# A change to a kernel

A Trainium2 kernel in Tile. Each change is traced through the code before it is run; then its result is given, and at the end why.

## The reference

~~~python
import numpy as np
import jax
import jax.numpy as jnp
def _softmax(x, axis=-1):
    return jax.nn.softmax(x, axis=axis)
def _gelu(x):
    return jax.nn.gelu(x, approximate=True)
def _silu(x):
    return jax.nn.silu(x)
def _sigmoid(x):
    return jax.nn.sigmoid(x)
def _layernorm(x, axis=-1, eps=1e-05):
    m = jnp.mean(x, axis=axis, keepdims=True)
    v = jnp.var(x, axis=axis, keepdims=True)
    return (x - m) / jnp.sqrt(v + eps)
def _scatter_add(tgt, idx, src, axis=0):
    return tgt.at[idx].add(src)
def _segment_sum(src, seg, n):
    return jax.ops.segment_sum(src, seg, n)
kernel_name = 'mk_sandwich_d1_jaxref_r4_d23767'
def setup_inputs(seed: int=0):
    np.random.seed(seed)
    _w = jnp.asarray
    def _L0_attn_setup():
        import jax, jax.numpy as jnp
        import numpy as np
        def log_g(x):
            return jnp.where(x >= 0, jnp.log(jax.nn.relu(x) + 0.5), -jax.nn.softplus(-x))
        key = jax.random.key(seed)
        k1, k2, k3 = jax.random.split(key, 3)
        B, S, D = (4, 1024, 512)
        D_INNER = int(D * 1.5)
        x = jax.random.normal(k1, (B, S, D), dtype=jnp.float32)
        w_hg = jax.random.normal(k2, (D, 2 * D_INNER), dtype=jnp.float32) * D ** (-0.5)
        w_out = jax.random.normal(k3, (D_INNER, D), dtype=jnp.float32) * D_INNER ** (-0.5)
        return {'x': x, 'w_hg': w_hg, 'w_out': w_out}
    _L0_attn_in = _L0_attn_setup()
    def _L0_ffn_setup():
        import jax, jax.numpy as jnp
        import numpy as np
        NUM_EXPERTS = 8
        TOP_K = 2
        EMB = 512
        MLP = 1024
        B, S = (4, 256)
        key = jax.random.key(seed)
        ks = jax.random.split(key, 5)
        scale_x = 1.0
        return {'x': jax.random.normal(ks[0], (B, S, EMB), dtype=jnp.float32), 'gate_kernel': jax.random.normal(ks[1], (EMB, NUM_EXPERTS), dtype=jnp.float32) / np.sqrt(EMB), 'w0_kernel': jax.random.normal(ks[2], (NUM_EXPERTS, EMB, MLP), dtype=jnp.float32) / np.sqrt(EMB), 'w1_kernel': jax.random.normal(ks[3], (NUM_EXPERTS, EMB, MLP), dtype=jnp.float32) / np.sqrt(EMB), 'wo_kernel': jax.random.normal(ks[4], (NUM_EXPERTS, MLP, EMB), dtype=jnp.float32) / np.sqrt(MLP)}
    _L0_ffn_in = _L0_ffn_setup()
    _d = {'L0_attn_x': _L0_attn_in['x'], 'L0_attn_w_hg': _L0_attn_in['w_hg'], 'L0_attn_w_out': _L0_attn_in['w_out'], 'L0_ffn_gate_kernel': _L0_ffn_in['gate_kernel'], 'L0_ffn_w0_kernel': _L0_ffn_in['w0_kernel'], 'L0_ffn_w1_kernel': _L0_ffn_in['w1_kernel'], 'L0_ffn_wo_kernel': _L0_ffn_in['wo_kernel']}
    _x0 = _d['L0_attn_x']
    _d['L0_attn_x'] = jax.random.normal(jax.random.fold_in(jax.random.key(seed), 1), (2, 1024, 512), dtype=_x0.dtype)
    del _x0
    return _d
def reference(L0_attn_x, L0_attn_w_hg, L0_attn_w_out, L0_ffn_gate_kernel, L0_ffn_w0_kernel, L0_ffn_w1_kernel, L0_ffn_wo_kernel):
    def _L0_attn_ref(x, w_hg, w_out):
        import jax, jax.numpy as jnp
        import numpy as np
        def log_g(x):
            return jnp.where(x >= 0, jnp.log(jax.nn.relu(x) + 0.5), -jax.nn.softplus(-x))
        hg = jnp.einsum('bsd,de->bse', x, w_hg)
        hidden, gate = jnp.split(hg, 2, axis=-1)
        log_coeffs = -jax.nn.softplus(gate)
        log_z = -jax.nn.softplus(-gate)
        log_values = log_z + log_g(hidden)
        a_star = jnp.cumsum(log_coeffs, axis=1)
        log_h = a_star + jax.lax.cumlogsumexp(log_values - a_star, axis=1)
        h = jnp.exp(log_h)
        out = jnp.einsum('bse,ed->bsd', h, w_out)
        return out
    def _L0_ffn_ref(x, gate_kernel, w0_kernel, w1_kernel, wo_kernel):
        import jax, jax.numpy as jnp
        import numpy as np
        NUM_EXPERTS = 8
        TOP_K = 2
        EMB = 512
        MLP = 1024
        B, S = (4, 256)
        gate_logits = jnp.einsum('bsd,de->bse', x, gate_kernel)
        top_k_weights, top_k_indices = jax.lax.top_k(gate_logits, TOP_K)
        top_k_weights = jax.nn.softmax(top_k_weights.astype(jnp.float32), axis=-1).astype(x.dtype)
        one_hot = jax.nn.one_hot(top_k_indices, NUM_EXPERTS, dtype=x.dtype)
        combine = jnp.einsum('bsk,bske->bse', top_k_weights, one_hot)
        h0 = jnp.einsum('bsd,edm->bsem', x, w0_kernel)
        h1 = jnp.einsum('bsd,edm->bsem', x, w1_kernel)
        inter = jax.nn.silu(h0) * h1
        out = jnp.einsum('bse,bsem,emd->bsd', combine, inter, wo_kernel)
        return out
    x = L0_attn_x
    x = x + _layernorm(_L0_attn_ref(_layernorm(x, axis=-1), L0_attn_w_hg, L0_attn_w_out), axis=-1)
    x = x + _layernorm(_L0_ffn_ref(_layernorm(x, axis=-1), L0_ffn_gate_kernel, L0_ffn_w0_kernel, L0_ffn_w1_kernel, L0_ffn_wo_kernel), axis=-1)
    return x
_drawn_inputs = setup_inputs
def setup_inputs(seed=0):
    import zlib
    import numpy as np
    out = dict(_drawn_inputs(seed))
    spreads = {}
    factors = {}
    for name, (base, spread) in spreads.items():
        noise = np.random.default_rng([zlib.crc32(name.encode()), seed]).standard_normal(out[name].shape)
        drawn = base * np.exp(spread * noise) if base else spread * noise
        out[name] = jnp.asarray(drawn.astype(out[name].dtype))
    for name, factor in factors.items():
        out[name] = (out[name] * factor).astype(out[name].dtype)
    return out
~~~

## The kernel

This version passes the check below.

~~~python
from contextlib import ExitStack
import concourse.bass as bass
import concourse.tile as tile
from concourse import mybir
from concourse.bass import ts
from concourse.masks import make_identity
from concourse._compat import with_exitstack
F32 = mybir.dt.float32
I32 = mybir.dt.int32
U32 = mybir.dt.uint32
AF = mybir.ActivationFunctionType
ALU = mybir.AluOpType
P = 128
EPS = 1e-5
@with_exitstack
def kernel_body(
    ctx: ExitStack,
    tc: tile.TileContext,
    x: bass.AP,
    w_hg: bass.AP,
    w_out: bass.AP,
    w_gate: bass.AP,
    w0: bass.AP,
    w1: bass.AP,
    wo: bass.AP,
    out: bass.AP,
):
    nc = tc.nc
    B, S, D = x.shape
    DI = w_out.shape[0]
    E = w_gate.shape[1]
    M = w0.shape[2]
    T = B * S
    CH = 512
    NB = T // CH
    BPS = S // CH
    NT = CH // P
    KD = D // P
    KE = DI // P
    KM = M // P
    G = 2
    NG = KM // G
    EG = 2
    NEG = KE // EG
    xf = x.rearrange("b s d -> (b s) d").rearrange("(n t p) d -> n p t d", p=P, t=NT)
    of = out.rearrange("b s d -> (b s) d").rearrange("(n t p) d -> n p t d", p=P, t=NT)
    const = ctx.enter_context(tc.tile_pool(name="const", bufs=1))
    wpool = ctx.enter_context(tc.tile_pool(name="wpool", bufs=NG))
    small = ctx.enter_context(tc.tile_pool(name="small", bufs=3))
    psum = ctx.enter_context(tc.tile_pool(name="psum", bufs=2, space=bass.MemoryType.PSUM))
    ident = const.tile([P, P], F32, tag="ident", name="ident")
    make_identity(nc, ident)
    eps = const.tile([P, 1], F32, tag="eps", name="eps")
    nc.gpsimd.memset(eps, EPS)
    iota_i = const.tile([P, E], I32, tag="iota_i", name="iota_i")
    nc.gpsimd.iota(iota_i, pattern=[[1, E]], base=0, channel_multiplier=0)
    iota = const.tile([P, E], F32, tag="iota", name="iota")
    nc.vector.tensor_copy(iota, iota_i)
    x_sb = [const.tile([P, NT, D], F32, tag=f"x{n}", name=f"x{n}") for n in range(NB)]
    yT = [const.tile([P, KD, CH], F32, tag=f"yT{n}", name=f"yT{n}") for n in range(NB)]
    comb = [const.tile([P, NT, E], F32, tag=f"comb{n}", name=f"comb{n}") for n in range(NB)]
    wg_sb = const.tile([P, KD, E], F32, tag="wg", name="wg_sb")
    def load_expert(e: int):
        t0, t1, t2 = [], [], []
        for g in range(NG):
            a = wpool.tile([P, KD, G * P], F32, tag="w0", name=f"w0_{e}_{g}")
            b = wpool.tile([P, KD, G * P], F32, tag="w1", name=f"w1_{e}_{g}")
            nc.sync.dma_start(a, w0[e, :, ts(g, G * P)].rearrange("(k p) m -> p k m", p=P))
            nc.sync.dma_start(b, w1[e, :, ts(g, G * P)].rearrange("(k p) m -> p k m", p=P))
            t0.append(a)
            t1.append(b)
        for g in range(NG):
            c = wpool.tile([P, G, D], F32, tag="wo", name=f"wo_{e}_{g}")
            nc.sync.dma_start(c, wo[e, ts(g, G * P), :].rearrange("(k p) d -> p k d", p=P))
            t2.append(c)
        return t0, t1, t2
    def ln_stats(tiles, name: str):
        mv = small.tile([P, NT, 2], F32, tag="mv", name=f"mv_{name}")
        for t, src in enumerate(tiles):
            st = small.tile([P, 6], F32, tag="bnst", name=f"bnst_{name}_{t}")
            nc.vector.bn_stats(st, src)
            nc.vector.bn_aggr(mv[:, t, :], st)
        rstd = small.tile([P, NT], F32, tag="rstd", name=f"rstd_{name}")
        nc.scalar.activation(rstd, mv[:, :, 1], AF.Sqrt, bias=eps)
        nc.vector.reciprocal(rstd, rstd)
        return mv, rstd
    with tc.tile_pool(name="win", bufs=1) as win, tc.tile_pool(name="wk", bufs=2) as wk:
        whg_sb = [win.tile([P, 2, KD, EG * P], F32, tag=f"whg{g}", name=f"whg{g}") for g in range(NEG)]
        wout_sb = win.tile([P, KE, D], F32, tag="wout", name="wout_sb")
        nc.sync.dma_start(x_sb[0], xf[0])
        for g in range(NEG):
            for half in range(2):
                (nc.sync, nc.scalar)[half].dma_start(
                    whg_sb[g][:, half],
                    w_hg[:, half * DI + g * EG * P : half * DI + (g + 1) * EG * P].rearrange(
                        "(k p) e -> p k e", p=P
                    ),
                )
        for n in range(1, NB):
            nc.sync.dma_start(x_sb[n], xf[n])
        nc.sync.dma_start(wout_sb, w_out.rearrange("(k p) d -> p k d", p=P))
        nc.sync.dma_start(wg_sb, w_gate.rearrange("(k p) e -> p k e", p=P))
        expert = load_expert(0)
        def normed_transposed(n: int, mv, rstd, dst, what: str):
            for t in range(NT):
                xn = wk.tile([P, D], F32, tag="xn", name=f"xn_{what}_{n}_{t}")
                nc.vector.tensor_scalar(
                    xn, x_sb[n][:, t, :], mv[:, t, 0:1], rstd[:, t : t + 1], ALU.subtract, ALU.mult
                )
                pt = psum.tile([P, KD, P], F32, tag="tp", name=f"pt_{what}_{n}_{t}")
                for k in range(KD):
                    nc.tensor.transpose(pt[:, k, :], xn[:, ts(k, P)], ident)
                nc.vector.tensor_copy(dst[:, :, ts(t, P)], pt)
        h_sb = {}
        def scan_block(n: int):
            mv, rstd = ln_stats([x_sb[n][:, t, :] for t in range(NT)], f"in_{n}")
            xT = wk.tile([P, KD, CH], F32, tag="xT", name=f"xT_{n}")
            normed_transposed(n, mv, rstd, xT, "in")
            h = wk.tile([P, KE, CH], F32, tag="h", name=f"h_{n}")
            h_sb[n] = h
            for ec in range(KE):
                ph = psum.tile([P, CH], F32, tag="pa", name=f"ph_{n}_{ec}")
                pg = psum.tile([P, CH], F32, tag="pb", name=f"pg_{n}_{ec}")
                for half, pp in ((1, pg), (0, ph)):
                    for k in range(KD):
                        nc.tensor.matmul(
                            pp,
                            whg_sb[ec // EG][:, half, k, ts(ec % EG, P)],
                            xT[:, k, :],
                            start=(k == 0),
                            stop=(k == KD - 1),
                        )
                z = wk.tile([P, CH], F32, tag="z", name=f"z_{n}_{ec}")
                c = wk.tile([P, CH], F32, tag="c", name=f"c_{n}_{ec}")
                s = wk.tile([P, CH], F32, tag="s", name=f"s_{n}_{ec}")
                nc.scalar.activation(z, pg, AF.Sigmoid)
                nc.scalar.activation(c, pg, AF.Sigmoid, scale=-1.0)
                nc.scalar.activation(s, ph, AF.Sigmoid)
                nc.vector.scalar_tensor_tensor(s, ph, 0.5, s, ALU.add, ALU.max)
                nc.vector.tensor_mul(z, z, s)
                first = n % BPS == 0
                nc.vector.tensor_tensor_scan(
                    h[:, ec, :],
                    c,
                    z,
                    0.0 if first else h_sb[n - 1][:, ec, CH - 1 : CH],
                    ALU.mult,
                    ALU.add,
                )
        def out_block(n: int):
            h = h_sb[n]
            for t in range(NT):
                po = psum.tile([P, D], F32, tag="po", name=f"pgru_{n}_{t}")
                for ec in range(KE):
                    nc.tensor.matmul(
                        po, h[:, ec, ts(t, P)], wout_sb[:, ec, :], start=(ec == 0), stop=(ec == KE - 1)
                    )
                st = small.tile([P, 6], F32, tag="bnst", name=f"bnst_gru_{n}_{t}")
                mv = small.tile([P, 2], F32, tag="mv1", name=f"mv_gru_{n}_{t}")
                rstd = small.tile([P, 1], F32, tag="rstd1", name=f"rstd_gru_{n}_{t}")
                nc.vector.bn_stats(st, po)
                nc.vector.bn_aggr(mv, st)
                nc.scalar.activation(rstd, mv[:, 1:2], AF.Sqrt, bias=eps)
                nc.vector.reciprocal(rstd, rstd)
                xn = wk.tile([P, D], F32, tag="xn", name=f"xn_gru_{n}_{t}")
                nc.vector.tensor_scalar(xn, po, mv[:, 0:1], rstd, ALU.subtract, ALU.mult)
                nc.vector.tensor_add(x_sb[n][:, t, :], x_sb[n][:, t, :], xn)
            mv, rstd = ln_stats([x_sb[n][:, t, :] for t in range(NT)], f"mid_{n}")
            normed_transposed(n, mv, rstd, yT[n], "mid")
            lg = small.tile([P, NT, E], F32, tag="lg", name=f"lg_{n}")
            mx = small.tile([P, NT, 8], F32, tag="mx", name=f"mx_{n}")
            ix = small.tile([P, NT, 8], U32, tag="ix", name=f"ix_{n}")
            for t in range(NT):
                pl = psum.tile([P, E], F32, tag="tp", name=f"pl_{n}_{t}")
                for k in range(KD):
                    nc.tensor.matmul(
                        pl, yT[n][:, k, ts(t, P)], wg_sb[:, k, :], start=(k == 0), stop=(k == KD - 1)
                    )
                nc.vector.tensor_copy(lg[:, t, :], pl)
                nc.vector.max(mx[:, t, :], lg[:, t, :])
                nc.vector.max_index(ix[:, t, :], mx[:, t, :], lg[:, t, :])
            fx = small.tile([P, NT, 2], F32, tag="fx", name=f"fx_{n}")
            nc.vector.tensor_copy(fx, ix[:, :, 0:2])
            df = small.tile([P, NT], F32, tag="df", name=f"df_{n}")
            nc.vector.tensor_sub(df, mx[:, :, 0], mx[:, :, 1])
            tw = small.tile([P, 2, NT], F32, tag="tw", name=f"tw_{n}")
            nc.scalar.activation(tw[:, 0, :], df, AF.Sigmoid)
            nc.scalar.activation(tw[:, 1, :], df, AF.Sigmoid, scale=-1.0)
            for t in range(NT):
                o2 = small.tile([P, E], F32, tag="o2", name=f"o2_{n}_{t}")
                nc.vector.tensor_scalar(
                    comb[n][:, t, :], iota, fx[:, t, 0:1], tw[:, 0, t : t + 1], ALU.is_equal, ALU.mult
                )
                nc.vector.tensor_scalar(o2, iota, fx[:, t, 1:2], tw[:, 1, t : t + 1], ALU.is_equal, ALU.mult)
                nc.vector.tensor_add(comb[n][:, t, :], comb[n][:, t, :], o2)
        scan_block(0)
        for n in range(1, NB):
            scan_block(n)
            out_block(n - 1)
        out_block(NB - 1)
    with tc.tile_pool(name="accp", bufs=1) as accp, tc.tile_pool(name="fk", bufs=2) as fk:
        acc = [accp.tile([P, NT, D], F32, tag=f"acc{n}", name=f"acc{n}") for n in range(NB)]
        def finish(n: int):
            mv, rstd = ln_stats([acc[n][:, t, :] for t in range(NT)], f"out_{n}")
            for t in range(NT):
                a = acc[n][:, t, :]
                nc.vector.tensor_scalar(a, a, mv[:, t, 0:1], rstd[:, t : t + 1], ALU.subtract, ALU.mult)
                nc.vector.tensor_add(a, a, x_sb[n][:, t, :])
                nc.sync.dma_start(of[n][:, t, :], a)
        for e in range(E):
            t0, t1, t2 = expert if e == 0 else load_expert(e)
            for n in range(NB):
                inter = []
                for m in range(KM):
                    p0 = psum.tile([P, CH], F32, tag="pa", name=f"p0_{e}_{n}_{m}")
                    p1 = psum.tile([P, CH], F32, tag="pb", name=f"p1_{e}_{n}_{m}")
                    for pp, w in ((p0, t0), (p1, t1)):
                        for k in range(KD):
                            nc.tensor.matmul(
                                pp,
                                w[m // G][:, k, ts(m % G, P)],
                                yT[n][:, k, :],
                                start=(k == 0),
                                stop=(k == KD - 1),
                            )
                    si = fk.tile([P, CH], F32, tag="si", name=f"si_{e}_{n}_{m}")
                    nc.scalar.activation(si, p0, AF.Silu)
                    it = fk.tile([P, CH], F32, tag="it", name=f"it_{e}_{n}_{m}", bufs=KM + 2)
                    nc.vector.tensor_mul(it, si, p1)
                    inter.append(it)
                for t in range(NT):
                    po = psum.tile([P, D], F32, tag="po", name=f"po_{e}_{n}_{t}")
                    for m in range(KM):
                        nc.tensor.matmul(
                            po,
                            inter[m][:, ts(t, P)],
                            t2[m // G][:, m % G, :],
                            start=(m == 0),
                            stop=(m == KM - 1),
                        )
                    a = acc[n][:, t, :]
                    cw = comb[n][:, t, e : e + 1]
                    if e == 0:
                        nc.vector.tensor_scalar(a, po, cw, None, ALU.mult)
                    else:
                        nc.vector.scalar_tensor_tensor(a, po, cw, a, ALU.mult, ALU.add)
                if e == E - 1:
                    finish(n)
_INS = [
    "L0_attn_x",
    "L0_attn_w_hg",
    "L0_attn_w_out",
    "L0_ffn_gate_kernel",
    "L0_ffn_w0_kernel",
    "L0_ffn_w1_kernel",
    "L0_ffn_wo_kernel",
]
_OUTS = [((2, 1024, 512), "float32")]
def kernel(**inputs):
    import numpy as _np
    import concourse.bacc as _bacc
    import concourse.tile as _tile
    from concourse import mybir as _mybir
    from concourse.bass_utils import run_bass_kernel_spmd as _run
    nc = _bacc.Bacc("TRN2", target_bir_lowering=False, num_devices=1)
    arrays, args = {}, []
    for name in _INS:
        a = _np.ascontiguousarray(inputs[name])
        arrays[f"in_{name}_dram"] = a
        args.append(nc.dram_tensor(f"in_{name}_dram", a.shape, _mybir.dt.from_np(a.dtype), kind="ExternalInput").ap())
    for i, (shape, dtype) in enumerate(_OUTS):
        dt = _mybir.dt.from_np(_np.dtype(dtype))
        args.append(nc.dram_tensor(f"out_{i}_dram", shape, dt, kind="ExternalOutput").ap())
    with _tile.TileContext(nc) as tc:
        kernel_body(tc, *args)
    r = _run(nc, [arrays], core_ids=[0])
    got = tuple(r.results[0][f"out_{i}_dram"] for i in range(len(_OUTS)))
    return got[0]
~~~

## The check

Each version is built for the chip and then run in the instruction-level simulator with its race detector on. The run must end, and the outputs must be finite and agree with the reference within bounds. A version can fail by a data race, a semaphore race, a deadlock, NaN or inf, wrong values, a read of memory that it has not written, or a refusal by the build. The simulator fills memory that was never written with NaN and refuses most reads of bytes that still belong to an earlier tile. Tile gives a tile its slot at its first write; tiles of one tag take their slots in the order in which the code first writes them, while other ready work may be reordered; a deadlock over slots is found when the kernel is built. The race detector takes semaphore waits and drains, with what follows from them, as order. Queue order serves between TensorE's matmuls and transposes, except in the row-tile case below; on another engine it does not order a compute instruction's write after an earlier compute instruction's read, whatever the distance. It also counts as data races, when nothing orders them, two engines on one PSUM bank and 32-partition quadrant, reads included; two matmuls from different row tiles of one tiling mode into one bank and quadrant; and two Pool instructions in which different Q7 cores both read or both write the same 16 partitions, the cores being counted from each operand's start partition. A wait on an engine's compute instruction covers its earlier compute instructions. Most reads of SBUF or PSUM bytes last written under another tensor's name are refused, padding included.

## Change 1, to the kernel above

~~~diff
--- before.py
+++ after.py
@@ -10,6 +10,8 @@
 U32 = mybir.dt.uint32
 AF = mybir.ActivationFunctionType
 ALU = mybir.AluOpType
+AX = mybir.AxisListType
+ET = mybir.EngineType
 P = 128
 EPS = 1e-5
 @with_exitstack
@@ -35,45 +37,66 @@
     NB = T // CH
     BPS = S // CH
     NT = CH // P
+    TT = T // P
     KD = D // P
     KE = DI // P
     KM = M // P
-    G = 2
-    NG = KM // G
     EG = 2
     NEG = KE // EG
+    HM = 512
+    NH = M // HM
+    KH = HM // P
+    NI = (2 * T + E * (P - 1)) // P
     xf = x.rearrange("b s d -> (b s) d").rearrange("(n t p) d -> n p t d", p=P, t=NT)
     of = out.rearrange("b s d -> (b s) d").rearrange("(n t p) d -> n p t d", p=P, t=NT)
+    xs = nc.dram_tensor("xs_scratch", (E * T, D), F32, kind="Internal").ap()
+    ys = nc.dram_tensor("ys_scratch", (NI * P, D), F32, kind="Internal").ap()
     const = ctx.enter_context(tc.tile_pool(name="const", bufs=1))
-    wpool = ctx.enter_context(tc.tile_pool(name="wpool", bufs=NG))
     small = ctx.enter_context(tc.tile_pool(name="small", bufs=3))
     psum = ctx.enter_context(tc.tile_pool(name="psum", bufs=2, space=bass.MemoryType.PSUM))
     ident = const.tile([P, P], F32, tag="ident", name="ident")
     make_identity(nc, ident)
+    ones = const.tile([P, P], F32, tag="ones", name="ones")
+    nc.gpsimd.memset(ones, 1.0)
+    before = const.tile([P, P], F32, tag="before", name="before")
+    nc.gpsimd.affine_select(
+        before, ones, pattern=[[1, P]], compare_op=ALU.is_gt, fill=0.0, base=0, channel_multiplier=-1
+    )
     eps = const.tile([P, 1], F32, tag="eps", name="eps")
     nc.gpsimd.memset(eps, EPS)
-    iota_i = const.tile([P, E], I32, tag="iota_i", name="iota_i")
-    nc.gpsimd.iota(iota_i, pattern=[[1, E]], base=0, channel_multiplier=0)
-    iota = const.tile([P, E], F32, tag="iota", name="iota")
-    nc.vector.tensor_copy(iota, iota_i)
+    def iota_f(shape, pattern, name: str):
+        i = const.tile(shape, I32, tag=f"{name}_i", name=f"{name}_i")
+        nc.gpsimd.iota(i, pattern=pattern, base=0, channel_multiplier=0)
+        f = const.tile(shape, F32, tag=name, name=name)
+        nc.vector.tensor_copy(f, i)
+        return f
+    iota = iota_f([P, NT, E], [[0, NT], [1, E]], "iota")
+    first_row = iota_f([P, NT, E], [[0, NT], [T, E]], "first_row")
+    thresholds = iota_f([P, E, TT], [[0, E], [P, TT]], "thresholds")
+    item_no = iota_f([P, NI, E], [[1, NI], [0, E]], "item_no")
     x_sb = [const.tile([P, NT, D], F32, tag=f"x{n}", name=f"x{n}") for n in range(NB)]
-    yT = [const.tile([P, KD, CH], F32, tag=f"yT{n}", name=f"yT{n}") for n in range(NB)]
-    comb = [const.tile([P, NT, E], F32, tag=f"comb{n}", name=f"comb{n}") for n in range(NB)]
     wg_sb = const.tile([P, KD, E], F32, tag="wg", name="wg_sb")
-    def load_expert(e: int):
-        t0, t1, t2 = [], [], []
-        for g in range(NG):
-            a = wpool.tile([P, KD, G * P], F32, tag="w0", name=f"w0_{e}_{g}")
-            b = wpool.tile([P, KD, G * P], F32, tag="w1", name=f"w1_{e}_{g}")
-            nc.sync.dma_start(a, w0[e, :, ts(g, G * P)].rearrange("(k p) m -> p k m", p=P))
-            nc.sync.dma_start(b, w1[e, :, ts(g, G * P)].rearrange("(k p) m -> p k m", p=P))
-            t0.append(a)
-            t1.append(b)
-        for g in range(NG):
-            c = wpool.tile([P, G, D], F32, tag="wo", name=f"wo_{e}_{g}")
-            nc.sync.dma_start(c, wo[e, ts(g, G * P), :].rearrange("(k p) d -> p k d", p=P))
-            t2.append(c)
-        return t0, t1, t2
+    hot = [const.tile([P, TT, E], F32, tag=f"hot{c}", name=f"hot{c}") for c in range(2)]
+    tw = const.tile([P, 2, TT], F32, tag="tw", name="tw")
+    row = const.tile([P, 2, TT], F32, tag="row", name="row")
+    row_i = const.tile([P, 2, TT], I32, tag="row_i", name="row_i")
+    taken = const.tile([P, E], F32, tag="taken", name="taken")
+    nc.gpsimd.memset(taken, 0.0)
+    def weight_tiles(pool, i: int):
+        a = [pool.tile([P, KD, HM], F32, tag=f"w0_{i}_{g}", name=f"w0_{i}_{g}") for g in range(NH)]
+        b = [pool.tile([P, KD, HM], F32, tag=f"w1_{i}_{g}", name=f"w1_{i}_{g}") for g in range(NH)]
+        c = [pool.tile([P, KH, D], F32, tag=f"wo_{i}_{g}", name=f"wo_{i}_{g}") for g in range(NH)]
+        return a, b, c
+    def load_weights(tiles, e):
+        a, b, c = tiles
+        for g in range(NH):
+            for t, w in ((a[g], w0), (b[g], w1)):
+                nc.sync.dma_start(
+                    t, w[e, :, ts(g, HM)].rearrange("o (k p) m -> p (o k) m", p=P)
+                )
+        for g in range(NH):
+            nc.sync.dma_start(c[g], wo[e, ts(g, HM), :].rearrange("o (k p) d -> p (o k) d", p=P))
+    weights = [weight_tiles(const, 0), None]
     def ln_stats(tiles, name: str):
         mv = small.tile([P, NT, 2], F32, tag="mv", name=f"mv_{name}")
         for t, src in enumerate(tiles):
@@ -100,10 +123,11 @@
             nc.sync.dma_start(x_sb[n], xf[n])
         nc.sync.dma_start(wout_sb, w_out.rearrange("(k p) d -> p k d", p=P))
         nc.sync.dma_start(wg_sb, w_gate.rearrange("(k p) e -> p k e", p=P))
-        expert = load_expert(0)
+        load_weights(weights[0], slice(0, 1))
         def normed_transposed(n: int, mv, rstd, dst, what: str):
-            for t in range(NT):
-                xn = wk.tile([P, D], F32, tag="xn", name=f"xn_{what}_{n}_{t}")
+            kept = []
+            for t in range(NT):
+                xn = wk.tile([P, D], F32, tag=f"xn_{what}", name=f"xn_{what}_{n}_{t}", bufs=(2, NT)[what == "mid"])
                 nc.vector.tensor_scalar(
                     xn, x_sb[n][:, t, :], mv[:, t, 0:1], rstd[:, t : t + 1], ALU.subtract, ALU.mult
                 )
@@ -111,10 +135,12 @@
                 for k in range(KD):
                     nc.tensor.transpose(pt[:, k, :], xn[:, ts(k, P)], ident)
                 nc.vector.tensor_copy(dst[:, :, ts(t, P)], pt)
+                kept.append(xn)
+            return kept
         h_sb = {}
         def scan_block(n: int):
             mv, rstd = ln_stats([x_sb[n][:, t, :] for t in range(NT)], f"in_{n}")
-            xT = wk.tile([P, KD, CH], F32, tag="xT", name=f"xT_{n}")
+            xT = wk.tile([P, KD, CH], F32, tag="xT", name=f"xT_{n}", bufs=1)
             normed_transposed(n, mv, rstd, xT, "in")
             h = wk.tile([P, KE, CH], F32, tag="h", name=f"h_{n}")
             h_sb[n] = h
@@ -162,11 +188,12 @@
                 nc.vector.bn_aggr(mv, st)
                 nc.scalar.activation(rstd, mv[:, 1:2], AF.Sqrt, bias=eps)
                 nc.vector.reciprocal(rstd, rstd)
-                xn = wk.tile([P, D], F32, tag="xn", name=f"xn_gru_{n}_{t}")
+                xn = wk.tile([P, D], F32, tag="xn_gru", name=f"xn_gru_{n}_{t}")
                 nc.vector.tensor_scalar(xn, po, mv[:, 0:1], rstd, ALU.subtract, ALU.mult)
                 nc.vector.tensor_add(x_sb[n][:, t, :], x_sb[n][:, t, :], xn)
             mv, rstd = ln_stats([x_sb[n][:, t, :] for t in range(NT)], f"mid_{n}")
-            normed_transposed(n, mv, rstd, yT[n], "mid")
+            yT = wk.tile([P, KD, CH], F32, tag="yT", name=f"yT_{n}", bufs=1)
+            y = normed_transposed(n, mv, rstd, yT, "mid")
             lg = small.tile([P, NT, E], F32, tag="lg", name=f"lg_{n}")
             mx = small.tile([P, NT, 8], F32, tag="mx", name=f"mx_{n}")
             ix = small.tile([P, NT, 8], U32, tag="ix", name=f"ix_{n}")
@@ -174,7 +201,7 @@
                 pl = psum.tile([P, E], F32, tag="tp", name=f"pl_{n}_{t}")
                 for k in range(KD):
                     nc.tensor.matmul(
-                        pl, yT[n][:, k, ts(t, P)], wg_sb[:, k, :], start=(k == 0), stop=(k == KD - 1)
+                        pl, yT[:, k, ts(t, P)], wg_sb[:, k, :], start=(k == 0), stop=(k == KD - 1)
                     )
                 nc.vector.tensor_copy(lg[:, t, :], pl)
                 nc.vector.max(mx[:, t, :], lg[:, t, :])
@@ -183,69 +210,168 @@
             nc.vector.tensor_copy(fx, ix[:, :, 0:2])
             df = small.tile([P, NT], F32, tag="df", name=f"df_{n}")
             nc.vector.tensor_sub(df, mx[:, :, 0], mx[:, :, 1])
-            tw = small.tile([P, 2, NT], F32, tag="tw", name=f"tw_{n}")
-            nc.scalar.activation(tw[:, 0, :], df, AF.Sigmoid)
-            nc.scalar.activation(tw[:, 1, :], df, AF.Sigmoid, scale=-1.0)
-            for t in range(NT):
-                o2 = small.tile([P, E], F32, tag="o2", name=f"o2_{n}_{t}")
-                nc.vector.tensor_scalar(
-                    comb[n][:, t, :], iota, fx[:, t, 0:1], tw[:, 0, t : t + 1], ALU.is_equal, ALU.mult
-                )
-                nc.vector.tensor_scalar(o2, iota, fx[:, t, 1:2], tw[:, 1, t : t + 1], ALU.is_equal, ALU.mult)
-                nc.vector.tensor_add(comb[n][:, t, :], comb[n][:, t, :], o2)
+            mine = slice(n * NT, (n + 1) * NT)
+            nc.scalar.activation(tw[:, 0, mine], df, AF.Sigmoid)
+            nc.scalar.activation(tw[:, 1, mine], df, AF.Sigmoid, scale=-1.0)
+            for c in range(2):
+                nc.vector.tensor_tensor(
+                    hot[c][:, mine, :], iota, fx[:, :, c : c + 1].to_broadcast([P, NT, E]), ALU.is_equal
+                )
+            both = small.tile([P, NT, E], F32, tag="both", name=f"both_{n}")
+            nc.vector.tensor_add(both, hot[0][:, mine, :], hot[1][:, mine, :])
+            pr = psum.tile([P, NT, E], F32, tag="tp", name=f"pr_{n}")
+            for t in range(NT):
+                sofar = small.tile([P, E], F32, tag="sofar", name=f"sofar_{n}_{t}", bufs=NT + 1)
+                nc.vector.tensor_copy(sofar, taken)
+                nc.tensor.matmul(pr[:, t, :], before, both[:, t, :], start=True, stop=False)
+                nc.tensor.matmul(pr[:, t, :], ones, sofar, start=False, stop=True)
+                nc.vector.tensor_add(taken, taken, both[:, t, :])
+            rank = small.tile([P, NT, E], F32, tag="rank", name=f"rank_{n}")
+            nc.vector.tensor_add(rank, pr, first_row)
+            for c in range(2):
+                pick = small.tile([P, NT, E], F32, tag="pick", name=f"pick_{n}_{c}")
+                nc.vector.tensor_mul(pick, rank, hot[c][:, mine, :])
+                nc.vector.tensor_reduce(row[:, c, mine], pick, AX.X, ALU.add)
+            nc.vector.tensor_copy(row_i[:, :, mine], row[:, :, mine])
+            for t in range(NT):
+                for c in range(2):
+                    nc.gpsimd.indirect_dma_start(
+                        xs,
+                        bass.IndirectOffsetOnAxis(ap=row_i[:, c, n * NT + t : n * NT + t + 1], axis=0),
+                        y[t],
+                        None,
+                    )
         scan_block(0)
         for n in range(1, NB):
             scan_block(n)
             out_block(n - 1)
         out_block(NB - 1)
-    with tc.tile_pool(name="accp", bufs=1) as accp, tc.tile_pool(name="fk", bufs=2) as fk:
-        acc = [accp.tile([P, NT, D], F32, tag=f"acc{n}", name=f"acc{n}") for n in range(NB)]
-        def finish(n: int):
-            mv, rstd = ln_stats([acc[n][:, t, :] for t in range(NT)], f"out_{n}")
-            for t in range(NT):
-                a = acc[n][:, t, :]
+        pc = psum.tile([P, E], F32, tag="tp", name="pc")
+        nc.tensor.matmul(pc, ones, taken, start=True, stop=True)
+        full = small.tile([P, E, TT], F32, tag="full", name="full", bufs=1)
+        nc.vector.tensor_tensor(full, pc.unsqueeze(2).to_broadcast([P, E, TT]), thresholds, ALU.is_gt)
+        count = small.tile([P, E], F32, tag="count", name="count", bufs=1)
+        nc.vector.tensor_reduce(count, full, AX.X, ALU.add)
+        nc.vector.tensor_scalar(count[:, 0:1], count[:, 0:1], 1.0, None, ALU.max)
+        end = small.tile([P, E], F32, tag="end", name="end", bufs=1)
+        nc.vector.tensor_tensor_scan(end, ones[:, 0:E], count, 0.0, ALU.mult, ALU.add)
+        shift = const.tile([P, E + 1], F32, tag="shift", name="shift")
+        nc.vector.memset(shift, 0.0)
+        nc.vector.tensor_sub(shift[:, 0:E], end, count)
+        nc.vector.scalar_tensor_tensor(
+            shift[:, 0:E], shift[:, 0:E], float(P), first_row[:, 0, :], ALU.mult, ALU.subtract
+        )
+        step = small.tile([P, E], F32, tag="step", name="step", bufs=1)
+        nc.vector.tensor_sub(step, shift[:, 0:E], shift[:, 1 : E + 1])
+        later = small.tile([P, NI, E], F32, tag="later", name="later", bufs=1)
+        nc.vector.tensor_tensor(later, end.unsqueeze(1).to_broadcast([P, NI, E]), item_no, ALU.is_gt)
+        table = small.tile([P, 2, NI], F32, tag="table", name="table", bufs=1)
+        nc.vector.tensor_reduce(table[:, 0, :], later, AX.X, ALU.add)
+        nc.vector.tensor_scalar(table[:, 0, :], table[:, 0, :], -1.0, float(E), ALU.mult, ALU.add)
+        nc.vector.tensor_scalar(table[:, 0, :], table[:, 0, :], float(E - 1), None, ALU.min)
+        nc.vector.tensor_mul(later, later, step.unsqueeze(1).to_broadcast([P, NI, E]))
+        nc.vector.tensor_reduce(table[:, 1, :], later, AX.X, ALU.add)
+        nc.vector.scalar_tensor_tensor(
+            table[:, 1, :], item_no[:, :, 0], float(P), table[:, 1, :], ALU.mult, ALU.subtract
+        )
+        table_i = const.tile([P, 2, NI], I32, tag="table_i", name="table_i")
+        nc.vector.tensor_copy(table_i, table)
+    where_i = const.tile([P, 2, TT], I32, tag="where_i", name="where_i")
+    for c in range(2):
+        pick = small.tile([P, TT, E], F32, tag="pick2", name=f"pick2_{c}")
+        nc.vector.tensor_mul(pick, hot[c], shift[:, 0:E].unsqueeze(1).to_broadcast([P, TT, E]))
+        at = small.tile([P, TT], F32, tag="at", name=f"at_{c}")
+        nc.vector.tensor_reduce(at, pick, AX.X, ALU.add)
+        nc.vector.tensor_add(at, at, row[:, c, :])
+        nc.vector.tensor_copy(where_i[:, c, :], at)
+    with tc.tile_pool(name="wpool", bufs=1) as wpool, tc.tile_pool(name="fk", bufs=2) as fk:
+        weights[1] = weight_tiles(wpool, 1)
+        xT = {}
+        def fetch(j: int):
+            at = nc.values_load(
+                table_i[0:1, 1, j : j + 1], engines=[ET.Activation], min_val=0, max_val=E * T - P
+            )
+            xi = fk.tile([P, D], F32, tag="xi", name=f"xi_{j}")
+            nc.scalar.dma_start(xi, xs[bass.ds(at, P), :])
+            if j > 0:
+                e = nc.values_load(table_i[0:1, 0, j : j + 1], engines=[ET.SP], min_val=0, max_val=E - 1)
+                load_weights(weights[j % 2], bass.ds(e, 1))
+            return xi
+        def turned(j: int, xi):
+            pt = psum.tile([P, KD, P], F32, tag="tp", name=f"pt_x_{j}")
+            for k in range(KD):
+                nc.tensor.transpose(pt[:, k, :], xi[:, ts(k, P)], ident)
+            t = fk.tile([P, KD, P], F32, tag="xTi", name=f"xTi_{j}")
+            nc.vector.tensor_copy(t, pt)
+            xT[j] = t
+        def up(j: int):
+            a, b, _ = weights[j % 2]
+            halves = []
+            for g in range(NH):
+                p0 = psum.tile([P, HM], F32, tag="pa", name=f"p0_{j}_{g}")
+                p1 = psum.tile([P, HM], F32, tag="pb", name=f"p1_{j}_{g}")
+                for pp, w in ((p0, a[g]), (p1, b[g])):
+                    for k in range(KD):
+                        nc.tensor.matmul(
+                            pp, xT[j][:, k, :], w[:, k, :], start=(k == 0), stop=(k == KD - 1)
+                        )
+                si = fk.tile([P, HM], F32, tag="si", name=f"si_{j}_{g}")
+                nc.scalar.activation(si, p0, AF.Silu)
+                it = fk.tile([P, HM], F32, tag="it", name=f"it_{j}_{g}", bufs=4)
+                nc.vector.tensor_mul(it, si, p1)
+                halves.append(it)
+            return halves
+        def down(j: int, halves):
+            c = weights[j % 2][2]
+            po = psum.tile([P, D], F32, tag="po", name=f"po_{j}")
+            for g in range(NH):
+                pt = psum.tile([P, KH, P], F32, tag="tp", name=f"pt_h_{j}_{g}")
+                for k in range(KH):
+                    nc.tensor.transpose(pt[:, k, :], halves[g][:, ts(k, P)], ident)
+                hT = fk.tile([P, KH, P], F32, tag="hT", name=f"hT_{j}_{g}", bufs=4)
+                nc.scalar.copy(hT, pt)
+                for k in range(KH):
+                    nc.tensor.matmul(
+                        po,
+                        hT[:, k, :],
+                        c[g][:, k, :],
+                        start=(g == 0 and k == 0),
+                        stop=(g == NH - 1 and k == KH - 1),
+                    )
+            yo = fk.tile([P, D], F32, tag="yo", name=f"yo_{j}")
+            nc.vector.tensor_copy(yo, po)
+            nc.scalar.dma_start(ys[ts(j, P), :], yo)
+        turned(0, fetch(0))
+        xi = fetch(1)
+        for j in range(NI):
+            halves = up(j)
+            if j + 1 < NI:
+                turned(j + 1, xi)
+            down(j, halves)
+            if j + 2 < NI:
+                xi = fetch(j + 2)
+        for n in range(NB):
+            acc = []
+            for t in range(NT):
+                g = n * NT + t
+                got = []
+                for c in range(2):
+                    yc = fk.tile([P, D], F32, tag=f"y{c}", name=f"y{c}_{g}", bufs=NT + 1)
+                    nc.gpsimd.indirect_dma_start(
+                        yc, None, ys, bass.IndirectOffsetOnAxis(ap=where_i[:, c, g : g + 1], axis=0)
+                    )
+                    got.append(yc)
+                nc.vector.tensor_scalar(got[0], got[0], tw[:, 0, g : g + 1], None, ALU.mult)
+                nc.vector.scalar_tensor_tensor(
+                    got[0], got[1], tw[:, 1, g : g + 1], got[0], ALU.mult, ALU.add
+                )
+                acc.append(got[0])
+            mv, rstd = ln_stats(acc, f"out_{n}")
+            for t in range(NT):
+                a = acc[t]
                 nc.vector.tensor_scalar(a, a, mv[:, t, 0:1], rstd[:, t : t + 1], ALU.subtract, ALU.mult)
                 nc.vector.tensor_add(a, a, x_sb[n][:, t, :])
                 nc.sync.dma_start(of[n][:, t, :], a)
-        for e in range(E):
-            t0, t1, t2 = expert if e == 0 else load_expert(e)
-            for n in range(NB):
-                inter = []
-                for m in range(KM):
-                    p0 = psum.tile([P, CH], F32, tag="pa", name=f"p0_{e}_{n}_{m}")
-                    p1 = psum.tile([P, CH], F32, tag="pb", name=f"p1_{e}_{n}_{m}")
-                    for pp, w in ((p0, t0), (p1, t1)):
-                        for k in range(KD):
-                            nc.tensor.matmul(
-                                pp,
-                                w[m // G][:, k, ts(m % G, P)],
-                                yT[n][:, k, :],
-                                start=(k == 0),
-                                stop=(k == KD - 1),
-                            )
-                    si = fk.tile([P, CH], F32, tag="si", name=f"si_{e}_{n}_{m}")
-                    nc.scalar.activation(si, p0, AF.Silu)
-                    it = fk.tile([P, CH], F32, tag="it", name=f"it_{e}_{n}_{m}", bufs=KM + 2)
-                    nc.vector.tensor_mul(it, si, p1)
-                    inter.append(it)
-                for t in range(NT):
-                    po = psum.tile([P, D], F32, tag="po", name=f"po_{e}_{n}_{t}")
-                    for m in range(KM):
-                        nc.tensor.matmul(
-                            po,
-                            inter[m][:, ts(t, P)],
-                            t2[m // G][:, m % G, :],
-                            start=(m == 0),
-                            stop=(m == KM - 1),
-                        )
-                    a = acc[n][:, t, :]
-                    cw = comb[n][:, t, e : e + 1]
-                    if e == 0:
-                        nc.vector.tensor_scalar(a, po, cw, None, ALU.mult)
-                    else:
-                        nc.vector.scalar_tensor_tensor(a, po, cw, a, ALU.mult, ALU.add)
-                if e == E - 1:
-                    finish(n)
 _INS = [
     "L0_attn_x",
     "L0_attn_w_hg",
~~~

### Trace

1. The diff, hunk by hunk.
 - Header: names `AX`, `ET`.
 - Constants: `TT`=16, `HM`=512, `NH`=2, `KH`=4, `NI`=(4096+1016)//128=39. DRAM scratch `xs` is (16384, 512) and `ys` is (4992, 512). New const tiles are `ones`, `before`, four iotas, `hot`, `tw`, `row`, `row_i`, `taken`, and weight set 0. `yT`, `comb` and the weight pool go.
 - `load_weights(weights[0], slice(0, 1))` replaces `load_expert(0)`.
 - `normed_transposed`: tag `xn` splits by use, and the `mid` tiles (4 bufs) are returned.
 - `scan_block`: `xT` drops to one slot. `out_block`: tag `xn_gru`, and `yT` moves to `wk` with one slot.
 - Routing: `hot`, `both`, `pr` (PSUM tag `tp`), `taken`, `rank`, `row_i`, and scatters into `xs`.
 - After the blocks: `pc`, `count`, `end`, `shift`, `table_i`, `where_i`.
 - Expert phase: `fetch`, `turned`, `up`, `down` over 39 items, then gathers from `ys`.

2. Space. In the const pool, x is 32 KiB, weight set 0 is 6 x 8 = 48 KiB, and the rest is about 7 KiB. In the first phase `win` is 24 + 12 KiB. `wk` is xn_in 4, xn_mid 8, xn_gru 4, xT 8, yT 8, h 24 and z/c/s 12, which is 68 KiB. That is about 191 KiB plus a few KiB of `small`, against about 208 KiB usable by the Trainium skill's SBUF page. The second phase (48 KiB of `wpool`, 52 KiB of `fk`) is smaller. PSUM keeps tags tp, pa, pb, po at two banks each, which is 8. It fits.

3. Does `pr` keep earlier columns when four groups share one bank? For t=0 the lines are `matmul(pr[:, t, :], before, ..., start=True)` and then `ones, sofar, start=False`. For t=1, `start=True` clears the bits of the bank, but not its data. Each group is closed before the next starts, so columns 0 to 7 keep their sum. The PSUM page of the Trainium skill states that only bits are cleared. Closed.

4. Is the rank right? `before[p, i]` is 1 where i - p > 0, so the matmul counts earlier tokens of the tile. `ones` with `sofar` adds all earlier tiles. `taken` is zeroed by `memset(taken, 0.0)` before its first copy. `first_row` is e*2048. A token's row is therefore e*2048 plus its rank inside expert e. All values stay below 16384, so fp32 is exact, and `row_i` is in range for `xs`. One token's two picks are different experts, so no row is repeated.

5. Slots of the first phase. `xn_mid` has 4 slots, and all four `y[t]` are held until the scatters. Block n+1's `xn_mid` waits for those scatters, which depend on block n's routing. `yT` and `xT` with one slot wait for reads issued earlier in the code. `sofar` has 5 slots for 4 uses. No cycle appears.

6. The table. `pc` gives the counts. `full` counts thresholds 0, 128, 256, ... below each count, so `count` = ceil(c/128). Expert 0 is raised to at least 1. `end` is the running sum. `shift[e]` = (end-count)*128 - e*2048, with `shift[8]` = 0. For item j, `later` is 1 for experts whose end exceeds j, so E minus its sum is the expert. The sum of `step` over those experts telescopes to shift[e(j)], and the row is j*128 - shift[e]. For j=0 that is row 0. If expert 0 has, say, 500 tokens, it has 4 items at rows 0, 128, 256, 384, and j=4 begins at row 2048. The arithmetic is right, and `where_i` maps a token to its row in `ys` in the same way.

7. Who wrote the bytes that `fetch` reads? The read is `nc.scalar.dma_start(xi, xs[bass.ds(at, P), :])`, a full 128 rows. The only writes to `xs` are the indirect scatters, one row for each token and choice: 2 x 16 x 128 = 4096 rows out of 16384. No line zeroes `xs`; it is declared `kind="Internal"` with no fill. With 500 tokens at expert 0, the item at row 384 covers rows 384 to 511, and rows 500 to 511 were never written. Only if every count were a multiple of 128 would the partial items vanish.

8. The surplus items, in case the counts fall kindly. Were all eight counts multiples of 128, the items would number 32 and j=32..38 would be surplus. For those `later` is all zero, so the expert is clamped to 7 and the row is j*128. For j=38 that is row 4864, which is row 768 of expert 2's region. It is unwritten unless expert 2 took more than 768 tokens; the average is 512. For j=32, row 4096 is expert 2's first tile, which is written. So a read of unwritten rows happens through partial tiles for random routing, and through surplus items as well when few partial tiles exist. The bounds `max_val=E * T - P` hold for every case, so nothing is out of range.

9. Could the unwritten rows be harmless, since their results are never gathered? `where_i` points only at real tokens, so on finite leftovers the design would work. Here never-written memory holds NaN, and such a read is itself a failure of the check. If the copy were let through, `nc.tensor.transpose(pt[:, k, :], xi[:, ts(k, P)], ident)` would carry NaN into `pt`, and then `xTi`, `p0`, `si` and `yo` would hold NaN for those rows. Whether the transpose spreads NaN to other columns through products with the identity's zeros does not matter, since NaN is on the way already.

10. Remaining places. Weight sets alternate by `j % 2`, and set j%2 is reloaded for j+2 in `fetch(j + 2)` after `down(j)`, so the write is traced after the last read. `it` has 4 slots for two per item. `y0` and `y1` have 5 slots with 4 held. Every `ys` row that is gathered was stored by `ys[ts(j, P), :]`, since the items in use do not exceed 39. Operands on GpSimd are SBUF or DRAM only. The order of scatter, fetch, store and gather on DRAM rests on Tile's access history; no line shows a gap there.

11. Weighing. The forecast fault is the load of a partial or surplus tile from `xs`, whose tail rows nothing wrote. It is met within the first few items, after a build that shows no obstacle. It does not depend on the schedule. The read comes first and NaN follows from it, so the forecast is a read of never-written memory, with NaN on the way as the other name for the same fault.

Verdict before the run: it reads memory that it has not written, or goes out of bounds (chance of passing: 10 in 100).

### Result

The version produced NaN or inf.

~~~text
NonfiniteError: xs_scratch has 3072 nan elements, 4.6875%
~~~

## Trying a fix

Steps 7 and 9 found it: of the 65536 elements in one 128-row window of `xs_scratch`, 3072 are NaN, which is 6 rows of 512. Every row that `fetch` may load needs a finite value before the scatters, surplus items included, so the whole scratch must be zeroed.

~~~diff
--- before.py
+++ after.py
@@ -125,4 +125,8 @@
         nc.sync.dma_start(wg_sb, w_gate.rearrange("(k p) e -> p k e", p=P))
         load_weights(weights[0], slice(0, 1))
+        zero = wk.tile([P, D], F32, tag="xn_gru", name="zero")
+        nc.gpsimd.memset(zero, 0.0)
+        for i in range(E * T // P):
+            nc.sync.dma_start(xs[ts(i, P), :], zero)
         def normed_transposed(n: int, mv, rstd, dst, what: str):
             kept = []
~~~

The 128 stores of 128 rows cover all 16384 rows of `xs`, so partial and surplus items load zeros or real rows. The zero tile borrows a slot of tag `xn_gru`, adding no SBUF, and its release needs only those stores. The new risk is order: each scatter must wait for every zero store, which rests on Tile tracking `xs` across indirect writes. A fault later in the expert phase may also have been hidden. A pass is likely. Chance of passing: 83 in 100.

The patched version passed the check.

The pass confirms that filling the rows removes the fault and that the order over `xs` holds. The patched version was not run on a chip. "the whole scratch must be zeroed" is false: only loaded rows need values, and surplus items stay below row 4992. The patch cures the fault but stores 16384 rows, and the scatters wait for that fill. Clearing only each expert's tail and the surplus rows would be narrower.

## Why change 1 failed

The rule comes from the check: memory never written holds NaN. Before the change nothing was packed through DRAM: tokens stayed in `yT`, which was written in full.

Harm on a chip is unclear: `where_i` never gathers the padding rows, so leftovers that stay finite through the products would be harmless. NaN leftovers could matter if the transpose against `ident`, which contracts over the token rows, carries them into other tokens; that stays open.

The trace in hindsight. The forecast was right: step 7 decided it, with "one row for each token and choice" against a full 128-row load. The run reported it under the other name that step 11 gave.

Step 10 is false where it says "`y0` and `y1` have 5 slots with 4 held". Only `got[0]`, the `y0` tile, enters `acc`; each `y1` tile is finished with after one `scalar_tensor_tensor`, so none is held.

Step 8's "the items would number 32" fails if expert 0 has no tokens, because `ALU.max` raises its count to 1 and makes 33. Its "when few partial tiles exist" is too narrow: the items reach 39 only when the padding comes to 896 rows, so surplus items can also exist with eight partial tiles.

Those surplus items are a second route to unwritten rows; the patched version fills those rows too. Step 8's "which is written" for row 4096 also needs expert 2 to have tokens: a count of 0 is a multiple of 128 too, and then that tile is unwritten.

To carry over. When a change packs routed rows into a scratch tensor and reads it back in fixed 128-row tiles, check who writes the tail of each expert's partial tile and the rows that surplus items load, even if no later gather uses them.
